# A change to a kernel

A Trainium2 kernel in raw Bass. Each change is traced through the code before it is run; then its result is given, and at the end why.

## The inputs

The reference program's inputs, by name, type and shape:

~~~text
L0_attn_a_hidden_states: float32 [2, 512, 512]
L0_attn_a_q_codes: int32 [512, 4096]
L0_attn_a_q_scales: float32 [4, 4096]
L0_attn_a_k_codes: int32 [512, 1024]
L0_attn_a_k_scales: float32 [4, 1024]
L0_attn_a_v_codes: int32 [512, 1024]
L0_attn_a_v_scales: float32 [4, 1024]
L0_attn_a_o_codes: int32 [4096, 512]
L0_attn_a_o_scales: float32 [32, 512]
L0_attn_b_Wq: float32 [512, 512]
L0_attn_b_Wk: float32 [512, 128]
L0_attn_b_Wv: float32 [512, 128]
L0_attn_b_Wo: float32 [512, 512]
L0_ffn_gate_w: float32 [8, 512]
L0_ffn_lora_A: float32 [8, 64, 512]
L0_ffn_lora_B: float32 [8, 512, 64]
~~~

## The kernel

This version passes the check below. Parts that the changes do not touch are left out, as marked.

~~~python
from contextlib import ExitStack
import numpy as np
import concourse.bass as bass
from concourse import mybir
F32 = mybir.dt.float32
F16 = mybir.dt.float16
BF16 = mybir.dt.bfloat16
I32 = mybir.dt.int32
U32 = mybir.dt.uint32
ALU = mybir.AluOpType
ACT = mybir.ActivationFunctionType
AX = mybir.AxisListType.X
P = 128
B, S, D = 2, 512, 512
TOK = B * S
NT = TOK // P
ST = S // P
KT = D // P
EPS = 1e-5
A_HEADS, KV_HEADS, A_HD = 32, 8, 128
GROUP = A_HEADS // KV_HEADS
B_HEADS, B_HD = 32, 16
B_ST = 4 * B_HD
B_VD = B_HD + 1
# ... lines 25 to 28 left out
PROJ_DN_B = 2.0 ** -15
# ... lines 30 to 50 left out
ROT_AT = [i for i, (n, _) in enumerate(PROJ) if n != "v"]
# ... lines 52 to 57 left out
        ("q", 5), ("c", 1), ("oo", 5), ("oo", 6),
        ("q", 6), ("c", 2), ("oo", 7), ("v", 1),
        ("q", 7), ("c", 3), ("n", ("k", 0)),
        ("n", ("q", 0)), ("c", 4), ("o", 0), ("o", 1),
        ("n", ("q", 1)), ("c", 5), ("o", 2)]
assert len(RING) == 28
TAIL_BANK = {3: 6, 4: 5, 5: 1, 6: 6, 7: 4}
T_OFF = {0: 0, 1: S, 3: S + 3 * P, 2: 2 * S}
# ... lines 66 to 72 stand in the diff
SETS = 2 * KV_HEADS
BOTH = 2
SET_STEPS = ((0, 3), (0, 2), (BOTH, 1), (1, 3), (1, 2))
CTX_STEPS = SETS - 3
B_STEPS = [(_q, _c, _i) for _q in range(2) for _c, _i in SET_STEPS]
for _q in range(SETS - 1):
    B_STEPS += [(_q + 2, _c, _i) for _c, _i in SET_STEPS[:4] if _q + 2 < SETS]
# ... lines 80 to 91 left out
LOTS = (("lora_a", "gate", "lora_b"), ("b_q", "b_kv", "b_o"))
WEIGHTS = LOTS[0] + LOTS[1]
W_COLS = {"lora_a": KT * EXPERTS * RANK, "lora_b": KT * D, "b_q": KT * D, "b_kv": KT * 2 * KV_HEADS * B_HD,
          "b_o": KT * D, "gate": KT * EXPERTS}
# ... lines 96 to 103 left out
def y_bank(m):
    return (1, 3)[m % 2] if NT <= m < NT + ST else 6 + m % 2
# ... lines 106 to 109 left out
def ring_holder(kind, k, place):
    i = ring_place(kind, k) - 4
    while i >= -28:
        held, back = RING[i % 28], i < 0
        before = held[0] in ("cc", "oo")
        if place == "start":
            there = not back and held[0] == "n"
        elif place == "first":
            there = held[0] == "n" if back else not before
        elif place == "last":
            there = back or held[0] != "n"
        elif place == "tail":
# ... lines 122 to 128 left out
def build(nc, t_in, out):
    ctx = ExitStack()
    with ctx:
        def sb(name, shape, dt):
            return ctx.enter_context(nc.sbuf_tensor(name, shape, dt))
        def sem(name):
            return ctx.enter_context(nc.semaphore(name))
        banks = ctx.enter_context(nc.psum_tensor("bank", [P, 8, 512], F32))
        bank = [banks[:, i] for i in range(8)]
        x = sb("x", [P, NT, D], F32)
        xt = sb("xt", [P, 2, KT, TOK], F16)
        xt_hi, xt_lo = xt[:, 0], xt[:, 1]
        xn = sb("xn", [P, 2, D], F32)
        rows = sb("rows", [P, 2, 2, D], F16)
# ... lines 143 to 157 left out
        w_hi = {n: sb(f"{n}_hi", [P, W_COLS[n]], F16) for n in LOTS[0]}
        w_lo = {n: sb(f"{n}_lo", [P, W_COLS[n]], F16) for n in LOTS[0]}
        bw_hi = sb("bw_hi", [P, sum(W_COLS[n] for n in LOTS[1])], F16)
        bw_lo = sb("bw_lo", [P, sum(W_COLS[n] for n in LOTS[1])], F16)
# ... lines 162 to 196 left out
        ocode = sa("ocode", [P, GROUP, D], I32)
        ocode_f = ocode[:].bitcast(F32)
        oscale = sa("oscale", [P, GROUP, D], F32)
        kvcode = sa("kvcode", [P, 2, KT, P], I32)
        kvcode_f = kvcode[:].bitcast(F32)
        kvscale = sa("kvscale", [P, 2, KT, P], F32)
        qcode = sa("qcode", [P, KT, 512], I32)
        qcode_f = qcode[:].bitcast(F32)
        qscale = sa("qscale", [P, KT, 512], F32)
        cos_a = sa("cos_a", [P, S], F32)
        sin_a = sa("sin_a", [P, S], F32)
        wq_hi = sa("wq_hi", [P, KT, 512], F16)
        wq_lo = sa("wq_lo", [P, KT, 512], F16)
        wkv_hi = sa("wkv_hi", [P, 2, KT, P], F16)
        wkv_lo = sa("wkv_lo", [P, 2, KT, P], F16)
        wo_hi = sa("wo_hi", [P, 2, GROUP, D], F16)
        wo_lo = sa("wo_lo", [P, 2, GROUP, D], F16)
# ... lines 214 to 217 left out
        q_hi = arena[:, 0:2048].bitcast(F16).rearrange("p (s n) -> p s n", s=8)
        q_lo = arena[:, 2048:4096].bitcast(F16).rearrange("p (s n) -> p s n", s=8)
        ctx_hi = arena[:, 4096:6144].bitcast(F16).rearrange("p (s n) -> p s n", s=8)
        ctx_lo = arena[:, 6144:8192].bitcast(F16).rearrange("p (s n) -> p s n", s=8)
        k_hi = arena[:, 8192:8704].bitcast(F16).rearrange("p (s n) -> p s n", s=B)
        k_lo = arena[:, 8704:9216].bitcast(F16).rearrange("p (s n) -> p s n", s=B)
        v_hi = arena[:, 9216:9728].bitcast(F16).rearrange("p (s n) -> p s n", s=B)
        v_lo = arena[:, 9728:10240].bitcast(F16).rearrange("p (s n) -> p s n", s=B)
        raw = {"lora_a": qcode_f.rearrange("p g n -> p (g n)"), "lora_b": qscale[:].rearrange("p g n -> p (g n)"),
               "gate": kvscale[:].rearrange("p i g n -> p (i g n)")[:, 0:W_COLS["gate"]],
               "b_kv": kvcode_f.rearrange("p i g n -> p (i g n)"), "b_q": ocode_f.rearrange("p g n -> p (g n)"),
               "b_o": oscale[:].rearrange("p g n -> p (g n)")}
        for n in WEIGHTS:
            assert raw[n].shape[1] == W_COLS[n]
        a_ctx.close()
        qt_b = sb("qt_b", [P, B_HEADS // 2, TOK], F16)
        kt_b = sb("kt_b", [P, KV_HEADS, TOK], F16)
# ... lines 235 to 242 stand in the diff
        topf = sb("topf", [P, NT, TOP_K], F32)
        dif = sb("dif", [P, NT, TOP_K], F32)
        ex = sb("ex", [P, NT, TOP_K], F32)
        exs = sb("exs", [P, NT, 1], F32)
        exr = sb("exr", [P, NT, 1], F32)
        wgt = sb("wgt", [P, NT, TOP_K], F32)
        chosen = sb("chosen", [P, NT, TOP_K, EXPERTS], F32)
# ... lines 250 to 256 left out
        rq1 = staged("rq1", [P, 2, D], F32)
        rq2 = staged("rq2", [P, 2, D], F32)
        rk1, rk2 = (hs[:, 1, c0:c0 + 2 * P].rearrange("p (i n) -> p i n", i=2) for c0 in (0, 2 * P))
        k_stack = staged("k_stack", [P, 2, KV_HEADS * 2 * B_ST], F16)
        q_stack = staged("q_stack", [P, 2, B_HEADS * B_ST], F16)
        stage.close()
        pt = sb("pt", [P, 8, TRI], F32)
# ... lines 264 to 269 stand in the diff
            return (s % 2, 0) if i == 3 else A_BANK[i]
        def a_rows(i, s):
            bk, o = a_bank(i, s)
            return bank[bk][:, o:o + (i + 1) * P]
        def turned_back(i, s):
            return a_rows(i, s).rearrange("p (c n) -> p c n", n=P)[:, ::-1]
        def heads_v(v, t):
            return v[:, t, 0:KV_HEADS * B_VD].rearrange("p (h d) -> p h d", d=B_VD)[:, :, 0:B_HD]
        d_const, d_ident, d_scale, d_out = (sem(n) for n in ("d_const", "d_ident", "d_scale", "d_out"))
        d_x = [sem(f"d_x{t}") for t in range(ST)] + [sem("d_x_rest")]
        d_raw, amaxw_done, redw, invw_done = ([sem(f"{n}{i}") for i in range(2)] for n in (
            "d_raw", "amaxw_done", "redw", "invw_done"))
        w_scaled, whi_done, wlo_done = (sem(n) for n in ("w_scaled", "whi_done", "wlo_done"))
        consts, chain, amaxq_done, redq, invq_done, eight_done, act_ready, top_done = (
            sem(n) for n in ("consts", "chain", "amaxq_done", "redq", "invq_done", "eight_done", "act_ready", "top_done"))
        ln_stat, ln_rstd, xn_ready, xt_ps, xthi_done, xt_done = (sem(n) for n in (
            "ln_stat", "ln_rstd", "xn_ready", "xt_ps", "xthi_done", "xt_done"))
        d_code = {n: sem(f"d_code_{n}") for n in ("q", "kv", "o")}
        d_wscale = {n: sem(f"d_wscale_{n}") for n in ("q", "kv", "o")}
        wfull_done, d_table = sem("wfull_done"), sem("d_table")
        code_first, q3_32, first_32, first_hi, shift_ready = (
            sem(n) for n in ("code_first", "q3_32", "first_32", "first_hi", "shift_ready"))
        whi, w32_done, q_code, kv_code, o_code = (sem(n) for n in ("whi", "w32_done", "q_code", "kv_code", "o_code"))
        q_w, kv_w, o_w = sem("q_w"), sem("kv_w"), sem("o_w")
        proj_ps, proj_read, rot_ready, rothi_done, rot_done, vhi_done = (sem(n) for n in (
            "proj_ps", "proj_read", "rot_ready", "rothi_done", "rot_done", "vhi_done"))
        s_ps, smax_done, shift_done, exp_done, rsum_down, rden_done, phi_done, plo_done = (sem(n) for n in (
            "s_ps", "smax_done", "shift_done", "exp_done", "rsum_down", "rden_done", "phi_done", "plo_done"))
        d_turned, d_rows = ([sem(f"{n}{i}") for i in range(2)] for n in ("d_turned", "d_rows"))
        ctx_ps, ctxhi_done, ctx_done, o_ps, o_added = (sem(n) for n in (
            "ctx_ps", "ctxhi_done", "ctx_done", "o_ps", "o_added"))
        g_ps, dif_done, ex_done, gate_step, h_ps, h_done, hs_done, mt_ps, mthi_done, mt_done, y_ps, y_added = (
            sem(n) for n in ("g_ps", "dif_done", "ex_done", "gate_step", "h_ps", "h_done", "hs_done",
                             "mt_ps", "mthi_done", "mt_done", "y_ps", "y_added"))
        bq_ps, bkv_ps, bq_mul, bk_mul, bq_rot, bk_rot, bq_hi, bk_hi, bv_done, bq_lo, bk_lo = (
            sem(n) for n in ("bq_ps", "bkv_ps", "bq_mul", "bk_mul", "bq_rot", "bk_rot", "bq_hi", "bk_hi",
# ... lines 306 to 311 stand in the diff
            sem(n) for n in ("d_sel", "bs_ps", "bs_read", "bsplit", "bsplit_done", "bk_ps", "bexp", "brden", "bctxt_ps",
                             "bctxt", "bctx_ps", "bctx"))
        def load_codes(eng, n, j):
            if n == "kv":
                for i, m in enumerate(n):
                    eng.dma_start(kvcode[:, i], t_in[f"{m}_codes"][bass.ds(j, 1)].rearrange("o p g n -> (o p) g n")
                                  ).then_inc(d_code[n], 16)
            else:
                eng.dma_start({"q": qcode, "o": ocode}[n][:],
                              t_in[f"{n}_codes"][bass.ds(j, 1)].rearrange("o p g n -> (o p) g n")
                              ).then_inc(d_code[n], 16)
        def load_scales(eng, n, j):
            if n == "kv":
                for i, m in enumerate(n):
                    eng.dma_start(kvscale[:, i].rearrange("p g n -> p (g n)"),
                                  t_in[f"{m}_scales"][bass.ds(j * 512, 512)].partition_broadcast(P)).then_inc(d_wscale[n], 16)
# ... lines 328 to 333 stand in the diff
        N_CONST = 3
        @block.sync
        def _(sp):
            x_in = t_in["x"].rearrange("b s d -> (b s) d").rearrange("(t p) d -> p t d", p=P)
            sp.dma_start(scn, t_in["scales"]).then_inc(d_scale, 16)
            sp.dma_start(ident[:], t_in["ident"]).then_inc(d_ident, 16)
            for t in range(ST):
                sp.dma_start(x[:, t], x_in[:, t]).then_inc(d_x[t], 16)
            load_codes(sp, "q", 0)
            load_scales(sp, "q", 0)
            for dst, src in ((cos_a, "cos_a"), (sin_a, "sin_a"), (mask_f, "mask")):
                sp.dma_start(dst[:], t_in[src]).then_inc(d_const, 16)
            sp.dma_start(x[:, ST:NT, :], x_in[:, ST:NT, :]).then_inc(d_x[ST], 16)
            load_codes(sp, "o", 0)
            load_scales(sp, "o", 0)
            for dst, src in ((cos_b, "cos_b"), (sin_b, "sin_b")):
                sp.dma_start(dst[:], t_in[src]).then_inc(d_table, 16)
            sp.dma_start(sel_f[:], t_in["sel"]).then_inc(d_sel, 16)
            def turn_head(j, s, first):
                sp.wait_ge(plo_done, 32 * j + 4 * s + 4)
                if not (first and s < 2):
                    sp.wait_ge(ctx_ps, 8 * j + s - 1)
                sp.dma_start_transpose(p_turned[:, s % 2], p_row[:, s % 2].rearrange("p c n -> p (c n)")
                                       ).then_inc(d_turned[s % 2], 16)
            for j in range(KV_HEADS):
                for s in range(8):
                    turn_head(j, s, j == 0)
            def turn_rows(c, t):
# ... lines 362 to 369 stand in the diff
            def turn_keys(t):
                sp.wait_ge(bk_lo, t + 1)
                sp.dma_start_transpose(kt_b[:, :, t * P:(t + 1) * P], k_stack[:, t % 2]).then_inc(d_k[t % 2], 16)
            def turn_max(q, c):
                sp.wait_ge(bsplit_done, 2 * q + c + 1)
                if q >= 2:
                    sp.wait_ge(d_mrows[c][q % 2], 32 * (q // 2))
                sp.dma_start_transpose(m_turned[:, q % 2, c].rearrange("p (i n) -> p i n", n=P),
                                       m_stack[:, q % 2, c].rearrange("p i n -> p (i n)")).then_inc(d_mturn[c], 16)
            def place_max(q, c):
                j, b = set_place(q)
                sp.wait_ge(d_mturn[c], 16 * (q + 1))
                for f in range(2):
                    two = slice(f * P // 2 + MAX_AT, f * P // 2 + MAX_AT + 2)
                    sp.dma_start(qt_b[two, 2 * j + c, b * S:(b + 1) * S], m_turned[two, q % 2, c]
                                 ).then_inc(d_mrows[c][q % 2], 16)
            sp.wait_ge(stacks_set, 2)
# ... lines 387 to 401 left out
            turn_max(2, 0)
            for q in range(2, SETS):
                turn_max(q, 1)
                place_max(q, 0)
                if q + 1 < SETS:
                    turn_max(q + 1, 0)
                place_max(q, 1)
# ... lines 409 to 415 stand in the diff
        @block.gpsimd
        def _(pool):
            pool.memset(minus_half[:], -0.5).then_inc(consts, 1)
            pool.memset(one[:], 1.0).then_inc(consts, 1)
            pool.memset(ones_q[:], 1.0).then_inc(consts, 1)
            pool.iota(iota_e[:], pattern=[[1, EXPERTS]], base=0, channel_multiplier=0,
                      allow_small_or_imprecise_dtypes=True).then_inc(consts, 1)
# ... lines 423 to 427 left out
            def dequant(n, code, scale, hi, lo):
                pool.tensor_tensor(hi, code, scale, ALU.mult).then_inc(whi, 1)
                pool.tensor_tensor(code, code, scale, ALU.mult).then_inc(w32_done, 1)
                pool.wait_ge(whi, n + 1)
                pool.wait_ge(w32_done, n + 1)
                return pool.tensor_tensor(lo, code, hi, ALU.subtract)
# ... lines 434 to 451 left out
            def rope_lo(j, name):
# ... lines 453 to 456 left out
                pool.tensor_tensor(lo[:, i], rt1[:, u % 2], hi[:, i], ALU.subtract).then_inc(rot_done, 1)
# ... lines 458 to 513 left out
            def first_product(name):
                code, scale, _, _ = first_place(name)
# ... lines 516 to 518 left out
                pool.tensor_tensor(code, code, scale, ALU.mult).then_inc(first_32, 1)
            def first_low(name):
                code, _, hi, lo = first_place(name)
                pool.wait_ge(first_32, FIRST_POOL.index(name) + 1)
                pool.wait_ge(first_hi, FIRST_HIGH.index(name) + 1)
                pool.tensor_tensor(lo, code, hi, ALU.subtract).then_inc(kv_w if name in ("k", "v") else q_w, 1)
# ... lines 525 to 556 left out
            def w_low(n, part, parts):
# ... lines 558 to 560 left out
                pool.tensor_tensor(w_lo[n][:, c], raw[n][:, c], w_hi[n][:, c], ALU.subtract).then_inc(wlo_done, 1)
# ... lines 562 to 571 left out
            for t in range(ST, NT):
                ln_rsqrt(1, t)
                w_low("lora_b", t - ST, 4)
            between = {ST + i: ("b_q", i, 4) for i in range(4)}
            def weighted(ph):
                for t in range(NT):
                    if t % HALF == 0:
# ... lines 579 to 585 stand in the diff
                                       ALU.mult).then_inc(hs_done, 1)
# ... lines 587 to 593 stand in the diff
            pool.memset(bv[:, :, 0:KV_HEADS * B_VD].rearrange("p t (h d) -> p t h d", d=B_VD)[:, :, :, B_HD:B_VD], 1.0
                        ).then_inc(zeros_done, 1)
            pool.memset(bv[:, :, KV_HEADS * B_VD:], 0.0).then_inc(zeros_done, 1)
            weighted(0)
            ln_rsqrt(2, 0)
            w_low("b_kv", 0, 2)
            ln_rsqrt(2, 1)
            w_low("b_kv", 1, 2)
            ln_rsqrt(2, 2)
            ln_rsqrt(2, 3)
# ... lines 604 to 609 stand in the diff
            pool.memset(k_stack[:].rearrange("p i n -> p (i n)").bitcast(F32).rearrange(
                "p (g w) -> p g w", w=B_ST // 2)[:, :, MAX_AT // 2:], twice).then_inc(stacks_set, 1)
            def keys_low(t):
                pool.wait_ge(bk_hi, t + 1)
                st = k_stack[:, t % 2].rearrange("p (h e a d) -> p h e a d", h=KV_HEADS, e=4, a=2)
                rk = rk1[:, t % 2].rearrange("p (h d) -> p h d", d=B_HD).unsqueeze(2)
                pool.tensor_tensor(st[:, :, 0:4:2, 1], rk.broadcast_to([P, KV_HEADS, 2, B_HD]), st[:, :, 0:4:2, 0],
                                   ALU.subtract).then_inc(bk_lo, 1)
# ... lines 618 to 625 left out
            def queries_low(t):
# ... lines 627 to 629 left out
                pool.tensor_tensor(st[:, :, 1, 0], rq1[:, i2].rearrange("p (h d) -> p h d", d=B_HD), st[:, :, 0, 0],
                                   ALU.subtract).then_inc(bq_lo, 1)
            def b_split(q, c):
# ... lines 633 to 635 left out
                term = m_stack[:, q % 2, c].rearrange("p i (f n) -> p i f n", f=2)[:, :, :, MAX_AT:MAX_AT + 2]
# ... lines 637 to 644 left out
                pool.tensor_tensor(term[..., 1], low, term[..., 0], ALU.subtract).then_inc(bsplit_done, 1)
# ... lines 646 to 650 left out
            for t in range(NT):
# ... lines 652 to 658 left out
                if t == NT - 2:
                    pool.wait_ge(zeros_done, 5)
# ... lines 661 to 677 left out
        def _(act):
            def ln_hi(c, t):
                act.wait_ge(xt_ps, NT * (c // 2) + t + 1)
                act.activation(xt_hi[:, :, t * P:(t + 1) * P],
                               bank[LN_BANK[c][t]][:].rearrange("p (k n) -> p k n", k=KT),
                               ACT.Copy, scale=X_UP).then_inc(xthi_done, 1)
            def row_hi(c, t):
# ... lines 685 to 687 left out
                act.activation(rows[:, t % 2, 0], bank[XN_BANK[c][t % 2]][:], ACT.Copy, scale=X_UP).then_inc(xthi_done, 1)
            def codes(j, n, code, code_f, loaded, count, done):
                act.wait_ge(loaded, count)
                for i, m in enumerate(n):
                    c = QUANT.index(m)
                    src, dst = (code[:, i], code_f[:, i]) if n == "kv" else (code[:], code_f[:])
                    last = act.activation(dst.rearrange("p a b -> p (a b)"), src.rearrange("p a b -> p (a b)"),
                                          ACT.Identity, bias=eight_q[:, c:c + 1], scale=inv_q[:, c:c + 1])
                last.then_inc(done, 1)
            def first_codes(name):
# ... lines 698 to 706 left out
                act.activation(dst, src, ACT.Identity, bias=eight_q[:, c:c + 1], scale=inv_q[:, c:c + 1]
                               ).then_inc(code_first, 1)
            def first_high(name):
# ... lines 710 to 719 left out
                act.activation(hi, w, ACT.Copy).then_inc(first_hi, 1)
            def act_norm(t):
                act.wait_ge(shift_ready, t - ST + 1)
                act.wait_ge(xt_ps, t - 1)
                act.activation(xn[:, t % 2], x[:, t], ACT.Identity, bias=ln_shift[:, t - ST:t - ST + 1],
                               scale=rstd[:, t:t + 1]).then_inc(xn_ready, 1)
# ... lines 726 to 745 left out
            def rope_hi(j, name):
# ... lines 747 to 749 left out
                act.activation((k_hi if kind == "k" else q_hi)[:, i], rt1[:, u % 2], ACT.Copy).then_inc(rothi_done, 1)
            def v_high(j, b):
                act.wait_ge(proj_ps, 12 * j + V_AT[b] + 1)
                act.activation(v_hi[:, b], bank[ring_bank("v", b)][:], ACT.Copy, scale=PROJ_DN
                               ).then_inc(vhi_done, 1)
            def a_exps(j, s):
                n = 8 * j + s
                act.wait_ge(smax_done, 4 * n + 4)
                act.activation(shift[:, s % 2], smax[:, s % 2], ACT.Copy, scale=c_score[:, 1:2]
                               ).then_inc(shift_done, 1)
                act.wait_ge(shift_done, n + 1)
                for i in PROB_ORDER:
                    c = A_ORDER.index(i)
                    act.activation(a_rows(i, s), a_rows(i, s), ACT.Exp, bias=shift[:, s % 2, c:c + 1], scale=c_score[:, 0:1],
                                   accum_out=bank[3][:, SUMS_AT + c:SUMS_AT + c + 1]).then_inc(exp_done, 1)
            def b_exps(q, which):
                home = GROUP * ((q + 1) % 2)
                for i in which:
# ... lines 768 to 776 left out
                    if i < 8:
                        f, part, c = i % 2, i // 2 % 2, i // 4
                        act.activation(pt[:, home + 2 * c + f, part * S:(part + 1) * S], ps, ACT.Exp,
                                       scale=c_score_b[:, 0:1]).then_inc(bexp, 1)
                    else:
                        f = i - 8
                        act.activation(pt[:, home + f:home + f + 3:2, 2 * S:TRI], ps.rearrange("p (c n) -> p c n", c=2),
                                       ACT.Exp, scale=c_score_b[:, 0:1]).then_inc(bexp, 1)
            def b_ctx_out(quad):
                act.wait_ge(bctxt_ps, quad + 1)
                act.activation(hs[:, quad % 2], bank[CTX_BANK][:], ACT.Copy).then_inc(bctxt, 1)
            def probs_high(j, s, first=False):
# ... lines 789 to 791 left out
                for i in PROB_ORDER:
                    c = A_ORDER.index(i)
                    act.activation(p_row[:, s % 2, HI_AT[i]:HI_AT[i] + P_STEP * i + 1:P_STEP], turned_back(i, s),
                                   ACT.Copy, scale=rden[:, s % 2, c:c + 1]).then_inc(phi_done, 1)
            def ctx_high(j, kind, s):
                act.wait_ge(ctx_ps, 8 * j + s + 1)
                act.activation(ctx_hi[:, s], bank[ring_bank(kind, s)][:], ACT.Copy, scale=1.0 / P_UP
# ... lines 799 to 889 left out
            def w_scale(n):
                i = WEIGHTS.index(n)
                act.wait_ge(invw_done[i // 3], 1)
                act.activation(raw[n], raw[n], ACT.Copy, scale=inv_w[:, i:i + 1]).then_inc(w_scaled, 1)
            def w_high(n):
                act.wait_ge(w_scaled, WEIGHTS.index(n) + 1)
                act.activation(w_hi[n][:], raw[n], ACT.Copy).then_inc(whi_done, 1)
# ... lines 897 to 901 left out
            row_hi(1, 0)
            row_hi(1, 1)
            ctx_high(KV_HEADS - 1, "cc", 7)
            row_hi(1, 2)
            w_scale("lora_b")
            row_hi(1, 3)
            w_high("lora_b")
# ... lines 909 to 917 stand in the diff
                act.activation(ex[:, ts], dif[:, ts], ACT.Exp, scale=c_gate[:, 0:1]).then_inc(ex_done, 1)
            def h_out(ph, t):
                act.wait_ge(h_ps, NT * ph + t + 1)
# ... lines 921 to 941 stand in the diff
                i2 = t % 2
                act.wait_ge(bk_mul, t + 1)
                act.activation(heads_v(bv, t), bank[6 + t % 2][:, P:2 * P].rearrange("p (h d) -> p h d", d=B_HD),
                               ACT.Copy, scale=PROJ_DN_B).then_inc(bv_done, 1)
                act.wait_ge(bq_rot, t + 1)
                if t >= 2:
                    act.wait_ge(d_q[t % 2], 16 * (t // 2))
                st = q_stack[:, i2].rearrange("p (h a e d) -> p h a e d", h=B_HEADS, a=2, e=2)
                rq = rq1[:, i2].rearrange("p (h d) -> p h d", d=B_HD).unsqueeze(2)
                act.activation(st[:, :, 0], rq.broadcast_to([P, B_HEADS, 2, B_HD]), ACT.Copy).then_inc(bq_hi, 1)
# ... lines 952 to 956 left out
                act.activation(st[:, :, :, 0], rk.broadcast_to([P, KV_HEADS, 4, B_HD]), ACT.Copy).then_inc(bk_hi, 1)
# ... lines 958 to 971 left out
            m_high(NT + ST, 1.0)
            m_high(NT + ST + 1, 1.0)
            row_hi(3, 1)
            m_high(NT + ST + 2, 1.0)
            m_high(NT + ST + 3, 1.0)
# ... lines 977 to 981 left out
        def _(pe):
            def three(out_ap, a_hi, a_lo, b_hi, b_lo, k, n, stop=True):
                pe.matmul(out_ap, a_hi, b_hi, start=(k == 0), stop=False)
                pe.matmul(out_ap, a_hi, b_lo, start=False, stop=False)
                return pe.matmul(out_ap, a_lo, b_hi, start=False, stop=(stop and k == n - 1))
            def ln_t(c, t):
                pe.wait_ge(xn_ready, NT * c + t + 1)
                if t >= 2:
                    pe.wait_ge(xt_done, NT * c + t - (c > 0 or t != NT - 1))
                for k in range(KT):
                    mm = pe.transpose(bank[LN_BANK[c][t]][:, k * P:(k + 1) * P],
                                      xn[:, t % 2, k * P:(k + 1) * P], ident[:])
                mm.then_inc(xt_ps, 1)
            def keep_busy(k, n):
                for _ in range(n):
# ... lines 997 to 1008 left out
            pe.wait_ge(xt_done, ST)
            def ring_wait(j, kind, k, place):
# ... lines 1011 to 1016 left out
                elif name in ("o", "oo"):
                    pe.wait_ge(o_added, NT * (j - back - (name == "oo")) + i + 1)
                elif name == "n":
# ... lines 1020 to 1022 left out
            def project(j, kind, s, place):
# ... lines 1024 to 1035 left out
                if (kind, s) == ("k", 1) and place == "first":
                    pe.wait_ge(xt_done, NT)
                if kind == "v":
                    for t in range(ST):
                        c0 = (b * ST + t) * P
                        for g in range(KT):
                            mm = three(o_ap[:, t * P:(t + 1) * P], xt_hi[:, g, c0:c0 + P], xt_lo[:, g, c0:c0 + P],
                                       wkv_hi[:, 1, g], wkv_lo[:, 1, g], g, KT)
                else:
                    for g in range(KT):
# ... lines 1046 to 1048 left out
                        mm = three(o_ap[:], a_hi, a_lo, xt_hi[:, g, cols], xt_lo[:, g, cols], g, KT)
                mm.then_inc(proj_ps, 1)
            def scores(j, s, first, zeros_to=None):
# ... lines 1052 to 1058 left out
                for i in A_ORDER:
# ... lines 1060 to 1073 left out
                    mm = pe.matmul(o_ap, q_lo[:, s, qs], k_hi[:, b, 0:w], start=False, stop=True)
                    if i != 0:
                        mm.then_inc(s_ps, 1)
            def a_pv(j, kind, s, ring_j, place):
# ... lines 1078 to 1083 left out
                for kt in range(ST):
# ... lines 1085 to 1092 left out
                    mm = pe.matmul(o_ap, v_lo[:, b, vs], hi, start=False, stop=(kt == ST - 1))
                mm.then_inc(ctx_ps, 1)
            def a_out(j, half, kind, t, ring_j, place):
# ... lines 1096 to 1101 left out
                for hh in range(GROUP):
                    mm = three(bank[ring_bank(kind, t)][:], ctx_hi[:, b * GROUP + hh, ts],
                               ctx_lo[:, b * GROUP + hh, ts], wo_hi[:, half, hh], wo_lo[:, half, hh], hh, GROUP)
                mm.then_inc(o_ps, 1)
            def tail_out(t, heads):
# ... lines 1107 to 1113 left out
                for hh in heads:
                    mm = three(bank[TAIL_BANK[t]][:], ctx_hi[:, b * GROUP + hh, ts], ctx_lo[:, b * GROUP + hh, ts],
                               wo_hi[:, 1, hh], wo_lo[:, 1, hh], hh, GROUP)
                if heads[-1] == GROUP - 1:
                    mm.then_inc(o_ps, 1)
# ... lines 1119 to 1178 left out
            def first_group():
# ... lines 1180 to 1183 left out
                pe.wait_ge(xt_done, ST + 2)
# ... lines 1185 to 1220 left out
            project(0, "q", 2, "first")
            ln_t(0, ST + 1)
            first_group()
            with pe.Fori(0, KV_HEADS // 2 - 1) as i:
                group(2 * i + 1, 1, "middle")
                group(2 * i + 2, 0, "middle")
            group(KV_HEADS - 1, 1, "last")
# ... lines 1228 to 1234 stand in the diff
                    mm = pe.transpose(bk[:, k * P:(k + 1) * P], src[:, k * P:(k + 1) * P], ident[:])
                mm.then_inc(mt_ps, 1)
# ... lines 1237 to 1249 stand in the diff
                wh = w_hi[name][:].rearrange("p (k n) -> p k n", k=KT)
                wl = w_lo[name][:].rearrange("p (k n) -> p k n", k=KT)
                ts = slice(t * P, (t + 1) * P)
                for k in ks:
                    mm = three(out_ap, xt_hi[:, k, ts], xt_lo[:, k, ts], wh[:, k], wl[:, k], k, KT)
                return mm
            def experts(ph):
                c = 1 + 2 * ph
                m0, f0 = ph * 2 * NT, ph * NT
# ... lines 1259 to 1261 left out
                for t in range(NT):
# ... lines 1263 to 1268 left out
                    if t == NT - 3 and ph == 0:
                        pe.wait_ge(amaxw_done[1], 3)
                        pe.transpose(bank[PEAK_BANK][0:3, 0:P], amax_w[:, 3:6], ident[:]).then_inc(redw[1], 1)
                    if t == HALF:
                        if ph == 0:
                            pe.wait_ge(o_added, NT * KV_HEADS)
                        else:
# ... lines 1276 to 1295 stand in the diff
                    ln_t(2, 1)
            experts(0)
            def b_mask(out_at):
                for n in range(2):
                    w = B_MASK_W + n * P
                    m = B_MASK + n * P // 2
                    for f in range(2):
                        rows = slice(f * P // 2, (f + 1) * P // 2)
                        mm = pe.matmul(out_at[f][:, n * P // 2:(n + 1) * P // 2], sel[rows, w:w + P],
                                       sel[rows, m:m + P // 2], start=False, stop=(n == 1))
                return mm
            def b_scores(q, c, i):
# ... lines 1308 to 1316 left out
                for pair, ti, o in pieces:
# ... lines 1318 to 1322 left out
                    mm = b_mask([bank[step_bank(at) + f][:, o + ti * P:o + (ti + 1) * P] for f in range(2)])
                mm.then_inc(bs_ps, 1)
            def b_keys(q, step):
# ... lines 1326 to 1340 left out
                for c, kt, o in pieces:
                    for f in heads:
                        rows = slice(f * P // 2, (f + 1) * P // 2)
                        mm = pe.matmul(out_at[f][:, o:o + S - kt * P], kt_b[rows, j, b * S + kt * P:b * S + (kt + 1) * P],
                                       qt_b[rows, 2 * j + c, b * S + kt * P:(b + 1) * S], start=True, stop=True)
                mm.then_inc(bk_ps, 2)
            pe.wait_ge(wlo_done, 9 + 4 + 2)
            def project_q(t, first=True, last=True):
                if first:
                    pe.wait_ge(xt_done, 2 * NT + t + 1)
                    if t >= 2:
                        pe.wait_ge(bq_mul, t - 1)
                mm = wide(bank[t % 2][:], t, "b_q", D, range(0 if first else KT // 2, KT if last else KT // 2))
                if last:
                    mm.then_inc(bq_ps, 1)
# ... lines 1356 to 1367 left out
            pe.wait_ge(xt_done, NT * 3)
            pe.wait_ge(zeros_done, 5)
# ... lines 1370 to 1390 left out
            def b_pv(quad, kt):
# ... lines 1392 to 1399 left out
                for hh in range(GROUP):
                    rows = slice(hh * P // GROUP, (hh + 1) * P // GROUP)
                    mm = pe.matmul(bank[CTX_BANK][rows, kt * P:S], bv[:, b * ST + kt, j * B_VD:j * B_VD + P // GROUP],
                                   pt[:, GROUP * ((quad + 1) % 2) + hh, T_OFF[kt]:T_OFF[kt] + w], start=(kt == 0),
                                   stop=(kt == ST - 1))
                if kt == ST - 1:
                    mm.then_inc(bctxt_ps, 1)
            def b_ctx_turn(quad):
# ... lines 1408 to 1415 left out
                for t in range(ST):
                    mm = pe.transpose(to[:, t * P:(t + 1) * P], hs[:, quad % 2, t * P:(t + 1) * P], ident[:])
                mm.then_inc(turned, 1)
# ... lines 1419 to 1453 left out
            turn(NT, ctx_b[:, 0], bs_read, len(B_STEPS))
            turn(NT + 1, ctx_b[:, 1], bs_read, len(B_STEPS))
# ... lines 1456 to 1473 left out
            turn(NT + 2, ctx_b[:, 2], bs_read, len(B_STEPS))
# ... lines 1475 to 1477 left out
            turn(NT + 3, ctx_b[:, 3], bs_read, len(B_STEPS))
# ... lines 1479 to 1481 left out
            for t in range(ST, NT):
                turn(NT + t, ctx_b[:, t], bctx, SETS - CTX_STEPS)
# ... lines 1484 to 1487 left out
        def _(dve):
# ... lines 1489 to 1506 left out
            def ln_norm(c, t):
                i = NT * c + t
                if c % 2:
                    dve.wait_ge(xt_done, i - 1)
                elif t >= 2:
# ... lines 1512 to 1514 left out
                dve.tensor_scalar(to, x[:, t], mv[:, t, 0:1], rstd[:, t:t + 1], ALU.subtract,
                                  ALU.mult).then_inc(xn_ready, 1)
            def row_lo(c, t):
                dve.wait_ge(xthi_done, NT * c + t + 1)
                dve.scalar_tensor_tensor(out=rows[:, t % 2, 1], in0=bank[XN_BANK[c][t % 2]][:], scalar=X_UP,
                                         in1=rows[:, t % 2, 0], op0=ALU.mult, op1=ALU.subtract).then_inc(xt_done, 1)
            def ln_lo(c, t):
                dve.wait_ge(xthi_done, NT * c + t + 1)
                dve.scalar_tensor_tensor(out=xt_lo[:, :, t * P:(t + 1) * P],
                                         in0=bank[LN_BANK[c][t]][:].rearrange("p (k n) -> p k n", k=KT),
                                         scalar=X_UP, in1=xt_hi[:, :, t * P:(t + 1) * P], op0=ALU.mult,
                                         op1=ALU.subtract).then_inc(xt_done, 1)
# ... lines 1527 to 1593 left out
            def v_low(j, b):
                dve.wait_ge(vhi_done, 2 * j + b + 1)
                dve.scalar_tensor_tensor(out=v_lo[:, b], in0=bank[ring_bank("v", b)][:], scalar=PROJ_DN,
                                         in1=v_hi[:, b], op0=ALU.mult, op1=ALU.subtract).then_inc(proj_read, 1)
# ... lines 1598 to 1614 left out
            def probs_low(j, s):
                n = 8 * j + s
                for k, i in enumerate(PROB_ORDER):
                    c = A_ORDER.index(i)
                    dve.wait_ge(phi_done, 4 * n + max(k + 1, 2))
                    dve.scalar_tensor_tensor(out=p_row[:, s % 2, LO_AT[i]:LO_AT[i] + P_STEP * i + 1:P_STEP],
                                             in0=turned_back(i, s), scalar=rden[:, s % 2, c:c + 1],
                                             in1=p_row[:, s % 2, HI_AT[i]:HI_AT[i] + P_STEP * i + 1:P_STEP],
                                             op0=ALU.mult, op1=ALU.subtract).then_inc(plo_done, 1)
            def ctx_low(j, kind, s):
                dve.wait_ge(ctxhi_done, 8 * j + s + 1)
                dve.scalar_tensor_tensor(out=ctx_lo[:, s], in0=bank[ring_bank(kind, s)][:], scalar=1.0 / P_UP,
                                         in1=ctx_hi[:, s], op0=ALU.mult, op1=ALU.subtract).then_inc(ctx_done, 1)
# ... lines 1628 to 1640 left out
            def w_factors(lot):
# ... lines 1642 to 1645 left out
                if lot == 0:
                    dve.tensor_tensor(c_ffn[:], p["lora_a"], p["lora_b"], ALU.mult).then_inc(chain, 1)
# ... lines 1648 to 1651 left out
                k_b = float(B_HD ** -0.5) * PROJ_DN_B ** 2 / (1024.0 * ROPE_DN_B ** 2)
# ... lines 1653 to 1659 left out
            def group(j, first, last):
# ... lines 1661 to 1708 left out
                if last:
                    w_largest("lora_b")
# ... lines 1711 to 1750 left out
            dve.tensor_tensor(wq_lo[:, :, last_head], qcode_f[:, :, last_head], wq_hi[:, :, last_head], ALU.subtract
# ... lines 1752 to 1794 left out
            def gate_choice(ph, h):
# ... lines 1796 to 1798 left out
                step(dve.tensor_copy(lg[:, ts], bank[GATE_BANK[ph][h]][:, 0:HALF * EXPERTS].rearrange(
# ... lines 1800 to 1803 left out
                dve.tensor_tensor(dif[:, ts], top[:, ts, 0:TOP_K], top[:, ts, 0:1].broadcast_to(pair),
                                  ALU.subtract).then_inc(dif_done, 1)
# ... lines 1806 to 1815 left out
                step(dve.reciprocal(exr[:, ts], exs[:, ts]))
                step(dve.tensor_tensor(wgt[:, ts], ex[:, ts], exr[:, ts].broadcast_to(pair), ALU.mult))
                step(dve.tensor_tensor(chosen[:, ts], chosen[:, ts], wgt[:, ts].unsqueeze(3).broadcast_to(all_e),
                                       ALU.mult))
                dve.tensor_tensor(wfull[:, ts], chosen[:, ts, 0], chosen[:, ts, 1], ALU.add).then_inc(wfull_done, 1)
            def m_low(m, scale):
                dve.wait_ge(mthi_done, m + 1)
# ... lines 1823 to 1828 stand in the diff
                                         op0=ALU.mult, op1=ALU.add).then_inc(y_added, 1)
            def y_stats(m, t, factor, after):
                y_add(m, t, factor)
                dve.wait_ge(y_added, m + 1)
                ln_stats(after, t)
            def experts(ph):
                m0 = ph * 2 * NT
                gate_choice(ph, 0)
# ... lines 1837 to 1849 stand in the diff
                    if t == NT - 1:
                        ln_norm(2, 1)
                        ln_lo(2, 0)
                        ln_norm(2, 2)
                        ln_lo(2, 1)
                    y_stats(m0 + t, t, c_ffn, 2)
                    if t == NT - 3:
# ... lines 1857 to 1887 left out
            def b_max(q, c, i):
# ... lines 1889 to 1896 left out
                elif i == 1:
# ... lines 1898 to 1921 left out
            b_max(0, 0, 3)
            b_max(0, 0, 2)
            b_max(0, BOTH, 1)
            rope_q(NT - 1)
            b_max(0, 1, 3)
            b_max(0, 1, 2)
            rope_k(NT - 1)
# ... lines 1929 to 1935 stand in the diff
                y_add(NT + t, t, c_out_b)
                dve.wait_ge(y_added, NT + t + 1)
                ln_stats(3, t)
            for q in range(SETS + 2):
                ahead2 = q + 2 < SETS
                if ahead2:
                    for c, i in SET_STEPS[:4]:
# ... lines 1943 to 1960 left out
            m_low(NT + ST, 1.0)
            out_add(3)
            m_low(NT + ST + 1, 1.0)
            ln_norm(3, 1)
            out_add(4)
            m_low(NT + ST + 2, 1.0)
            row_lo(3, 1)
            y_add(NT + 5, 5, c_out_b)
            m_low(NT + ST + 3, 1.0)
# ... lines 1970 to 2012 left out
def kernel(**inputs):
# ... lines 2014 to 2017 left out
    tiles = lambda w: w.reshape(KT, P, -1).transpose(1, 0, 2).reshape(P, -1)
    def even_odd(w, heads):
        return w.reshape(-1, heads, A_HD // 2, 2).swapaxes(2, 3).reshape(w.shape)
    def by_group(w):
        return w.reshape(KT, P, KV_HEADS, -1).transpose(2, 1, 0, 3)
    def scales_by_group(w):
        return w.reshape(KT, KV_HEADS, -1).transpose(1, 0, 2).reshape(-1)
    q, k = even_odd(a[pre + "q_codes"], A_HEADS), even_odd(a[pre + "k_codes"], KV_HEADS)
    qs, ks = even_odd(a[pre + "q_scales"], A_HEADS), even_odd(a[pre + "k_scales"], KV_HEADS)
    scales = [v.reshape(P, -1) for v in (scales_by_group(qs), scales_by_group(ks), scales_by_group(a[pre + "v_scales"]),
                                         a[pre + "o_scales"])]
    lora_a, lora_b = a["L0_ffn_lora_A"], a["L0_ffn_lora_B"]
    arrays = {
        "x": a[pre + "hidden_states"], "scales": np.concatenate(scales, axis=1),
        "q_codes": by_group(q), "k_codes": by_group(k), "v_codes": by_group(a[pre + "v_codes"]),
        "o_codes": a[pre + "o_codes"].reshape(KV_HEADS, GROUP, P, D).transpose(0, 2, 1, 3),
        "q_scales": scales_by_group(qs), "k_scales": scales_by_group(ks),
        "v_scales": scales_by_group(a[pre + "v_scales"]), "o_scales": a[pre + "o_scales"].reshape(-1),
        "lora_a": tiles(lora_a.reshape(EXPERTS * RANK, D).T),
        "lora_b": tiles(lora_b.transpose(0, 2, 1).reshape(EXPERTS * RANK, D)),
# ... lines 2038 to 2046 left out
    out = nc.dram_tensor("out", (B, S, D), F32, kind="ExternalOutput").ap()
# ... lines 2048 to 2050 left out
~~~

## The check

Each version is built for the chip and then run in the instruction-level simulator with its race detector on. The run must end, and the outputs must be finite and agree with the reference within bounds. A version can fail by a data race, a semaphore race, a deadlock, NaN or inf, wrong values, a read of memory that it has not written, or a refusal by the build. The simulator fills memory that was never written with NaN and refuses most reads of bytes that still belong to an earlier tile. The race detector takes semaphore waits and drains, with what follows from them, as order. Queue order serves between TensorE's matmuls and transposes, except in the row-tile case below; on another engine it does not order a compute instruction's write after an earlier compute instruction's read, whatever the distance. It also counts as data races, when nothing orders them, two engines on one PSUM bank and 32-partition quadrant, reads included; two matmuls from different row tiles of one tiling mode into one bank and quadrant; and two Pool instructions in which different Q7 cores both read or both write the same 16 partitions, the cores being counted from each operand's start partition. A wait on an engine's compute instruction covers its earlier compute instructions. Most reads of SBUF or PSUM bytes last written under another tensor's name are refused, padding included.

## Change 1, to the kernel above

~~~diff
--- before.py
+++ after.py
@@ -66,7 +66,7 @@
 LN_BANK = {0: (0, 1, 0, 1, 6, 1, 6, 6), 2: (2, 3, 2, 3, 2, 3, 2, 3)}
 XN_BANK = {1: (3, 2), 3: (4, 3)}
 HALF = NT // 2
-GATE_BANK = [(7, 4), (5, 7)]
+GATE_BANK = [(7, 4), (5, 2)]
 MT_BANK = [2, 0]
 PEAK_BANK = 5
 CTX_BANK = 5
@@ -235,8 +235,8 @@
         bv = sb("bv", [P, NT, KV_HEADS * B_VD + P // GROUP - B_VD + 1], F32)
         ctx_b = sb("ctx_b", [P, NT, D], F32)
         hs = sb("hs", [P, 2, D], F32)
-        mt_hi = sb("mt_hi", [P, 2, D], F16)
-        mt_lo = sb("mt_lo", [P, 2, D], F16)
+        mt = sb("mt", [P, 3, 2, D], F16)
+        mt_hi, mt_lo = mt[:, 0:2, 0], mt[:, 0:2, 1]
         lg = sb("lg", [P, NT, EXPERTS], F32)
         top = sb("top", [P, NT, 8], F32)
         topi = sb("topi", [P, NT, 8], U32)
@@ -264,6 +264,7 @@
         rden_b = sb("rden_b", [P, ST, GROUP], F32)
         m_stack = sb("m_stack", [P, 2, 2, ST, P], F16)
         m_turned = rows
+        m_rows = m_stack[:].rearrange("p k c i n -> p k c (i n)")
         def key_bank(load):
             return bank[KEY_BANKS[load % 3]]
         def a_bank(i, s):
@@ -306,6 +307,7 @@
                              "bv_done", "bq_lo", "bk_lo"))
         bkept, zeros_done, stacks_set = (sem(n) for n in ("bkept", "zeros_done", "stacks_set"))
         d_mturn = [sem(f"d_mturn{c}") for c in range(2)]
+        d_m = [sem(f"d_m{i}") for i in range(3)]
         d_mrows = [[sem(f"d_mrows{c}{i}") for i in range(2)] for c in range(2)]
         d_q, d_k = ([sem(f"{n}{i}") for i in range(2)] for n in ("d_q", "d_k"))
         d_sel, bs_ps, bs_read, bsplit, bsplit_done, bk_ps, bexp, brden, bctxt_ps, bctxt, bctx_ps, bctx = (
@@ -328,6 +330,9 @@
             else:
                 eng.dma_start({"q": qscale, "o": oscale}[n][:].rearrange("p g n -> p (g n)"),
                               t_in[f"{n}_scales"][bass.ds(j * 2048, 2048)].partition_broadcast(P)).then_inc(d_wscale[n], 16)
+        def m_place(ph, t):
+            n = NT * ph + t
+            return n % 3, 16 * (n // 3 + 1)
         def rows_landed(c, t):
             return 16 * (HALF * (c // 2) + t // 2 + 1)
         block = ctx.enter_context(nc.Block())
@@ -362,8 +367,19 @@
                 sp.wait_ge(xt_done, NT * c + t + 1)
                 sp.dma_start_transpose(xt[:, :, :, t * P:(t + 1) * P].rearrange("p i k n -> p (i k) n"),
                                        rows[:, t % 2].rearrange("p i n -> p (i n)")).then_inc(d_rows[t % 2], 16)
+            def turn_hidden(ph, t):
+                place, _ = m_place(ph, t)
+                sp.wait_ge(mt_done, 2 * NT * ph + t + 1)
+                if t >= 3:
+                    sp.wait_ge(y_ps, 2 * NT * ph + t - 2)
+                elif ph:
+                    sp.wait_ge(y_ps, 2 * NT * ph)
+                sp.dma_start_transpose(mt[:, place].rearrange("p i (k n) -> p (i k) n", n=P),
+                                       m_rows[:, t % 2].rearrange("p i n -> p (i n)")).then_inc(d_m[place], 16)
             for t in range(NT):
                 turn_rows(1, t)
+            for t in range(NT):
+                turn_hidden(0, t)
             def turn_queries(t):
                 sp.wait_ge(bq_lo, t + 1)
                 sp.dma_start_transpose(qt_b[:, :, t * P:(t + 1) * P], q_stack[:, t % 2]).then_inc(d_q[t % 2], 16)
@@ -409,7 +425,11 @@
             for t in range(NT):
                 turn_rows(3, t)
             o_out = out.rearrange("b s d -> (b s) d").rearrange("(t p) d -> p t d", p=P)
+            for t in range(3):
+                turn_hidden(1, t)
             for t in range(NT):
+                if t + 3 < NT:
+                    turn_hidden(1, t + 3)
                 sp.wait_ge(y_added, NT + B * ST + t + 1)
                 sp.dma_start(o_out[:, t, :], x[:, t, :]).then_inc(d_out, 16)
             sp.wait_ge(d_out, 16 * NT)
@@ -579,7 +599,7 @@
                         pool.wait_ge(wfull_done, 2 * ph + t // HALF + 1)
                     pool.wait_ge(h_done, NT * ph + t + 1)
                     if t >= 2:
-                        pool.wait_ge(mt_ps, 2 * NT * ph + t - 1)
+                        pool.wait_ge(mt_done, 2 * NT * ph + t - 1)
                     pool.tensor_tensor(hs[:, t % 2].rearrange("p (e r) -> p e r", e=EXPERTS),
                                        hidden[:, t].rearrange("p (e r) -> p e r", e=EXPERTS),
                                        wfull[:, t].unsqueeze(2).broadcast_to([P, EXPERTS, RANK]),
@@ -587,7 +607,6 @@
                     if ph == 0 and t in between:
                         w_low(*between[t])
             pool.wait_ge(wlo_done, 9)
-            pool.memset(m_stack[:].rearrange("p k c i n -> p (k c i n)").bitcast(F32), 0.0).then_inc(zeros_done, 1)
             pool.memset(max_dn[:], MAX_DN).then_inc(zeros_done, 1)
             pool.wait_ge(d_sel, 16)
             pool.tensor_tensor(sel[:], sel_f[:], one[:].broadcast_to([P, B_CONSTS]), ALU.mult).then_inc(zeros_done, 1)
@@ -604,6 +623,10 @@
             for t in range(ST, NT):
                 w_low("b_o", t - ST, 4)
                 ln_rsqrt(2, t)
+            for t in range(NT - 2, NT):
+                place, landed = m_place(0, t)
+                pool.wait_ge(d_m[place], landed)
+            pool.memset(m_stack[:].rearrange("p k c i n -> p (k c i n)").bitcast(F32), 0.0).then_inc(zeros_done, 1)
             twice = float(np.full(2, MAX_W, np.float16).view(np.float32)[0])
             pool.memset(q_stack[:].rearrange("p i n -> p (i n)").bitcast(F32).rearrange(
                 "p (g w) -> p g w", w=B_ST // 2)[:, :, MAX_AT // 2:], 0.0).then_inc(stacks_set, 1)
@@ -909,9 +932,15 @@
             row_hi(1, ST)
             beside = [(w, n) for n in LOTS[1] for w in (w_scale, w_high)]
             def m_high(m, src_scale):
-                act.wait_ge(mt_ps, m + 1)
+                act.wait_ge(mt_ps, m - NT + 1)
                 act.activation(mt_hi[:, m % 2], bank[MT_BANK[m % 2]][:],
                                ACT.Copy, scale=src_scale).then_inc(mthi_done, 1)
+            def rows_high(ph, t):
+                act.wait_ge(hs_done, NT * ph + t + 1)
+                if NT * ph + t >= 2:
+                    place, landed = m_place(0, NT * ph + t - 2)
+                    act.wait_ge(d_m[place], landed)
+                act.activation(m_rows[:, t % 2, 0], hs[:, t % 2], ACT.Copy, scale=PROJ_DN_B).then_inc(mthi_done, 1)
             def gate_exp(ph, h):
                 ts = slice(h * HALF, (h + 1) * HALF)
                 act.wait_ge(dif_done, 2 * ph + h + 1)
@@ -921,21 +950,22 @@
                 act.activation(hidden[:, t], bank[t % 2][:], ACT.Copy).then_inc(h_done, 1)
             def experts(ph):
                 c = 1 + 2 * ph
-                m0 = ph * 2 * NT
                 for t in range(3):
                     h_out(ph, t)
                     row_hi(c, 5 + t)
-                for t in range(3, NT - 1):
-                    h_out(ph, t)
-                    if t == 3:
-                        gate_exp(ph, 0)
-                m_high(m0, PROJ_DN_B)
+                h_out(ph, 3)
+                gate_exp(ph, 0)
+                h_out(ph, 4)
+                h_out(ph, 5)
+                rows_high(ph, 0)
+                h_out(ph, 6)
+                rows_high(ph, 1)
                 gate_exp(ph, 1)
                 h_out(ph, NT - 1)
-                for t in range(1, NT):
-                    m_high(m0 + t, PROJ_DN_B)
-                    if ph == 0 and t < NT - 1:
-                        w, n = beside[t - 1]
+                for t in range(2, NT):
+                    rows_high(ph, t)
+                    if ph == 0:
+                        w, n = beside[t - 2]
                         w(n)
             experts(0)
             def stack_high(t):
@@ -1228,7 +1258,7 @@
             tail()
             def turn(m, src, ready, count):
                 pe.wait_ge(ready, count)
-                if m >= 2:
+                if m >= NT + 2:
                     pe.wait_ge(mt_done, m - 1)
                 bk = bank[MT_BANK[m % 2]]
                 for k in range(KT):
@@ -1237,13 +1267,19 @@
             def second(m, name, first=True, last=True):
                 wh = w_hi[name][:].rearrange("p (k n) -> p k n", k=KT)
                 wl = w_lo[name][:].rearrange("p (k n) -> p k n", k=KT)
+                place = m % 2
+                if name == "lora_b":
+                    place, landed = m_place(m // (2 * NT), m % NT)
                 if first:
-                    pe.wait_ge(mt_done, m + 1)
+                    if name == "lora_b":
+                        pe.wait_ge(d_m[place], landed)
+                    else:
+                        pe.wait_ge(mt_done, m + 1)
                     if m >= 2:
                         pe.wait_ge(y_added, m - 1)
                 for k in range(0 if first else KT // 2, KT if last else KT // 2):
                     ks = slice(k * P, (k + 1) * P)
-                    mm = three(bank[y_bank(m)][:], mt_hi[:, m % 2, ks], mt_lo[:, m % 2, ks], wh[:, k], wl[:, k], k, KT)
+                    mm = three(bank[y_bank(m)][:], mt[:, place, 0, ks], mt[:, place, 1, ks], wh[:, k], wl[:, k], k, KT)
                 if last:
                     mm.then_inc(y_ps, 1)
             def wide(out_ap, t, name, n, ks=range(KT)):
@@ -1276,20 +1312,13 @@
                             pe.wait_ge(y_added, 2 * NT)
                     e0 = t % HALF * EXPERTS
                     wide(bank[GATE_BANK[ph][t // HALF]][:, e0:e0 + EXPERTS], t, "gate", EXPERTS).then_inc(g_ps, 1)
-                    if t == NT - 1:
-                        pe.wait_ge(xt_done, NT * (c + 1))
-                        turn(m0, hs[:, 0], hs_done, f0 + 1)
                     if t >= 2:
                         pe.wait_ge(h_done, f0 + t - 1)
                     wide(bank[t % 2][:], t, "lora_a", D).then_inc(h_ps, 1)
                 if ph == 0:
                     pe.wait_ge(wlo_done, 9)
-                pe.wait_ge(h_done, f0 + NT - 1)
                 for t in range(NT):
-                    if t + 1 < NT:
-                        turn(m0 + t + 1, hs[:, (t + 1) % 2], hs_done, f0 + t + 2)
-                    elif ph == 0:
-                        pe.wait_ge(mt_done, NT - 1)
+                    if ph == 0 and t == NT - 1:
                         ln_t(2, 0)
                     second(m0 + t, "lora_b")
                 if ph == 0:
@@ -1823,6 +1852,10 @@
                 dve.scalar_tensor_tensor(out=mt_lo[:, m % 2],
                                          in0=bank[MT_BANK[m % 2]][:], scalar=scale, in1=mt_hi[:, m % 2],
                                          op0=ALU.mult, op1=ALU.subtract).then_inc(mt_done, 1)
+            def rows_low(ph, t):
+                dve.wait_ge(mthi_done, 2 * NT * ph + t + 1)
+                dve.scalar_tensor_tensor(out=m_rows[:, t % 2, 1], in0=hs[:, t % 2], scalar=PROJ_DN_B,
+                                         in1=m_rows[:, t % 2, 0], op0=ALU.mult, op1=ALU.subtract).then_inc(mt_done, 1)
             def y_add(m, t, factor):
                 dve.wait_ge(y_ps, m + 1)
                 dve.scalar_tensor_tensor(out=x[:, t], in0=bank[y_bank(m)][:], scalar=factor[:, 0:1], in1=x[:, t],
@@ -1837,13 +1870,14 @@
                 gate_weights(ph, 0)
                 if ph == 0:
                     w_factors(1)
-                m_low(m0, PROJ_DN_B)
+                rows_low(ph, 0)
+                rows_low(ph, 1)
                 gate_choice(ph, 1)
-                m_low(m0 + 1, PROJ_DN_B)
                 gate_weights(ph, 1)
+                rows_low(ph, 2)
                 for t in range(NT):
-                    if 0 < t < NT - 1:
-                        m_low(m0 + t + 1, PROJ_DN_B)
+                    if t + 3 < NT:
+                        rows_low(ph, t + 3)
                     if ph:
                         y_add(m0 + t, t, c_ffn)
                         continue
@@ -1929,7 +1963,7 @@
             for c, i in SET_STEPS:
                 b_max(1, c, i)
             def m_both(m):
-                dve.wait_ge(mt_ps, m + 1)
+                dve.wait_ge(mt_ps, m - NT + 1)
                 dve.tensor_copy(mt_hi[:, m % 2], bank[MT_BANK[m % 2]][:]).then_inc(mthi_done, 1)
                 m_low(m, 1.0)
             def out_add(t):
~~~

### Trace

1. Hunks in order.
- `GATE_BANK[1]` becomes (5, 2).
- `mt_hi`/`mt_lo` become views of `mt` [P,3,2,D] F16: 6144 bytes per partition against 4096.
- `m_rows` is a view of `m_stack`.
- `d_m` has three semaphores. `m_place` gives slot n%3 and count 16*(n//3+1).
- SP gains `turn_hidden` in both phases.
- Pool's `hs` reuse waits on `mt_done`. The `m_stack` memset moves after `d_m` waits.
- ACT gains `rows_high`, DVE gains `rows_low`; `m_high` and `m_both` wait `m-NT+1`.
- PE loses the experts' turns and the waits `xt_done NT*(c+1)`, `h_done f0+NT-1`, `mt_done NT-1`. `second` reads `mt[:, place]`.

2. Shapes. `m_rows[:, k]` is [P,2,512], flattened to [P,1024] of 2 bytes. The target `p (i k) n` is [P,8,128]: hi blocks 0-3, lo blocks 4-7. Block k holds features on partitions and tokens on columns, which `mt[:, place, 0, ks]` needs. It lies in SBUF with 128 partitions, on an HWDGE queue. `rows_high` and `rows_low` read and write SBUF only, with both DVE inputs starting at partition 0. The scale PROJ_DN_B is the one formerly applied on the bank. Values match.

3. Can one `d_m` semaphore have two DMAs in flight? n=0 and n=3 share slot 0. `turn_hidden(0,3)` waits `y_ps >= 1`, set by `second(0)`, which waited `d_m[0] >= 16`. n=6 waits `y_ps >= 4`, so `second(3)` waited 32. For ph 1, n=8 uses slot 2 with count 48 and waits `y_ps >= 16`; n=11 waits `y_ps >= 17`, after `second(16)` waited 48, and its own count is 64. Each predecessor has fully landed, and only the full count is used. This also closes the overwrite of `mt` while PE reads.

4. Is `m_rows[t%2]` overwritten under a transpose? At n=2 `rows_high` waits `m_place(0,0)` = (0, 16); at n=7, n-2=5 gives (2, 32); at n=8, 6 gives (0, 48); at n=15, 13 gives (1, 80). Slot 1 receives n=1,4,7,10,13, so 80 is the fifth. `rows_low` follows through `mthi_done`. The DMA waits `mt_done >= 2*NT*ph+t+1`, so hi and lo are both written.

5. Counts. `mt_done`: 8 `rows_low`, 8 `m_low`, 8 `rows_low`; phase 1 starts at 17, as written. `mthi_done` runs the same way. `mt_ps` now counts only m=8..15: `m_both(8)` waits 1, `m_high(15)` waits 8. `turn(10)` waits `mt_done >= 9`, the release of bank 2 by `m_low(8)`. `turn(8)` and `turn(9)` need no earlier turn in their banks; their other gate is `bs_read`.

6. `hs` reuse. Pool at t=2 waits `mt_done >= 1`; `rows_low(0,0)` itself waited for `rows_high(0,0)`, so both readers are finished. In phase 1, t=2 waits 17. For t=0,1 of phase 1 the earlier `hs` readers are PE's transposes; `h_done >= 9` comes from a later PE matmul, which covers them. ACT's later `b_ctx_out` follows `bctxt_ps`, after `second(7)`, which waited on `d_m` n=7 and so on `mt_done` 8.

7. Removed PE waits. `xt_done NT*(c+1)` kept the turn off bank 2, where `row_hi(1,7)` and `row_lo(1,7)` read. The next PE write there in phase 0 is `ln_t(2,0)`, gated by `xn_ready >= 17`; that DVE instruction is later than `row_lo(1,7)`, which had waited for ACT. `h_done NT-1` guarded bank 0: `project_q` follows `second(7)`, whose chain includes `hs_done` 8 and `h_done` 8. `mt_done NT-1` guarded a turn that no longer exists.

8. Gate bank 2 in phase 1. Its last earlier user is `turn(14)`, read for m=14. At t==HALF PE waits `y_added >= 2*NT`; `y_add(15)` needs `second(15)`, which waited `mt_done >= 16`. Closed before the first gate matmul into bank 2. `second(1)` in phase 0 overwrites gate bank 7, but its `d_m` chain follows `gate_choice(0,0)` on DVE. Phase 1's y banks 6 and 7 hold no gate.

9. Does the moved memset race or starve? Pool waits (0,48) and (1,48), the last transposes of both slots, so rows are not zeroed early. `zeros_done` still totals five: `max_dn`, `sel`, two `bv` memsets, `m_stack`. The printed waits use 5. Zeroing precedes Pool's own `zeros_done` wait at NT-2 and the max terms. In phase 1 rows overwrite `m_stack` only after `h_done`, behind all the scores fed by those max terms.

10. Deadlock in phase 0. PE reaches gate(7) needing `h_done` 5, from ACT before `rows_high(0,0)`. ACT's `rows_high(0,0)` needs `hs_done` 1, hence `gate_exp(0,0)`, already issued. `gate_exp(ph,1)` needs `gate_choice(0,1)`, behind `rows_low` 0 and 1, both fed. `rows_high(5)` needs transpose 3, which needs `second(0)`, which needs transpose 0 only. DVE at t=4 issues `rows_low(7)`, needing transpose 5 and `y_ps` 3: met. Pool's `between` b_q at t=4 needs `w_high("b_q")`, issued after `rows_high(3)`; with `beside[t-2]`, t=2..7 covers all six entries. No cycle.

11. Deadlock in phase 1. Three transposes are issued first; at t=0 SP issues n=11 needing `y_ps` 17 and `mt_done` 20. DVE issues `rows_low(1,3)` before `y_add(16)`, and it needs transpose n=9 only. At t=4 SP issues transpose 7 before its store. It advances.

12. Memory. `m_stack` was formerly memset before `weighted(0)`; its new first write follows `h_done`, behind `h_ps` from PE after `tail()`, so no earlier tenant is in use by PE. Both halves of a row slot are written under `m_stack` before the transpose. `mt` adds 2048 bytes; the shifted tensors and the total depend on omitted allocations, so no sum can be formed. `mt[:, 2]` is written by DMA before `second(2)` reads it. All transposes issue from SP, one stream; the Trainium skill's page "DMA: Bandwidth & Descriptors" makes concurrent transpose streams the hazard.

13. Weighing. No printed line leaves an access open. The riskiest new access is the transpose into a reused `mt` slot and its shared semaphore, closed by `sp.wait_ge(y_ps, 2 * NT * ph + t - 2)`. The residue is the 2 KiB shift over omitted allocations. Forecast: the version passes.

Verdict before the run: it passes the check (chance of passing: 83 in 100).

### Result

The version passed the check. It also gave the right result on a Trainium2 chip.

## Why change 1 passed

A near version failed with a data race:

~~~text
PsumBankConflict: PSUM bank conflict (core 0): PE WRITE(bank) and the earlier DVE READ(bank) both use PSUM bank 7, partitions 0-31, and nothing orders them: the earlier instruction is DVE instruction #1766 and engine PE is only synchronized with DVE instructions through #1765.
Prior Instruction I-10522 : DVE TensorCopy wait:S[g_ps]>=16 out=[dt.float32@lg_set+32:[[64, 128], [1, 32]]] in=[dt.float32@bank_set+3584:[[4096, 128], [1, 32]]]  update:S[gate_step]++1
[cut]
~~~

From that version to this one:

~~~diff
--- before.py
+++ after.py
@@ -67,5 +67,5 @@
 XN_BANK = {1: (3, 2), 3: (4, 3)}
 HALF = NT // 2
-GATE_BANK = [(7, 4), (5, 7)]
+GATE_BANK = [(7, 4), (5, 2)]
 MT_BANK = [2, 0]
 PEAK_BANK = 5
~~~

The riskiest spot is the second gate half of phase 1. `GATE_BANK` now puts it in bank 2. The near version put it in bank 7, and `y_bank(17)` is also 6 + 17 % 2 = 7.

DVE now issues `rows_low(ph, 1)` before `gate_choice(ph, 1)`. `second(17)` waits on `d_m` for n = 9. That transpose needs `mt_done` 18, the increment of `rows_low(1, 1)`. Its other wait, `y_added` 16, is older. Nothing makes PE wait for the later gate copy.

The message matches. The copy waits `g_ps>=16`, writes `lg_set+32`, and reads `bank_set+3584`, which is 7 × 512. PE is synchronized one DVE instruction short, through #1765, likely `rows_low(1, 1)`. The PE write is likely `second(17)`.

The passing kernel before the change had bank 7 too. There `m_low(m0 + 1, PROJ_DN_B)` came after `gate_choice(ph, 1)`, and `second` waited `mt_done, m + 1`, so the copy was covered.

With `(5, 2)`, phase 1's y products stay in banks 6 and 7, and the turns that used bank 2 are gone from `experts`. The earlier use of bank 2, by `turn(14)`, is closed by `pe.wait_ge(y_added, 2 * NT)`. The rule on one bank and quadrant comes from the check and the message. The PSUM page states the same hazard for the chip.

The trace in hindsight. The forecast was right. Step 8 decided it: the `y_added` 16 wait closes bank 2 before the gate matmuls, and "Phase 1's y banks 6 and 7 hold no gate" is what the near version violates. The trace did not note that `rows_low(1, 1)` now precedes `gate_choice(1, 1)`, which leaves the copy uncovered if it stays in bank 7.

Step 7's order of `row_lo(1,7)` before the norm behind `ln_t(2,0)` rests on left-out lines, as do step 12's space total and earlier tenants. The pass settles the space doubt and, for this build, those orders.

To carry over. When a semaphore increment that a PE write waits on moves ahead of another DVE read of PSUM, check whether that write's bank is the one still being read, separately for each phase's bank assignment.
